# A change to a kernel

A Trainium2 kernel in raw Bass. Each change is traced through the code before it is run; then its result is given, and at the end why.

## The inputs

The reference program's inputs, by name, type and shape:

~~~text
x: float32 [8192, 128]
adj: float32 [8192, 8192]
L0_gnn_gcn_w: float32 [128, 128]
L0_gnn_gcn_b: float32 [128]
L0_gnn_ln_g: float32 [128]
L0_gnn_ln_b: float32 [128]
L0_gnn_w_in: float32 [128, 512]
L0_gnn_conv_w: float32 [256, 4]
L0_gnn_conv_b: float32 [256]
L0_gnn_w_xp: float32 [256, 40]
L0_gnn_w_dt: float32 [8, 256]
L0_gnn_b_dt: float32 [256]
L0_gnn_A_log: float32 [256, 16]
L0_gnn_D_skip: float32 [256]
L0_gnn_w_out: float32 [256, 128]
L0_ffn_W_ih: float32 [512, 128]
L0_ffn_W_hh: float32 [512, 128]
L0_ffn_b_ih: float32 [512]
L0_ffn_b_hh: float32 [512]
L0_ffn_W_lin: float32 [2, 128]
L0_ffn_b_lin: float32 [2]
L0_ffn_fw_att: float32 [1, 128]
L0_ffn_bw_att: float32 [1, 128]
~~~

## The kernel

This version passes the check below. Parts that the changes do not touch are left out, as marked.

~~~python
from contextlib import ExitStack
import numpy as np
import concourse.bass as bass
from concourse import mybir
N = 8192
D = 128
P = 128
CH = 512
NC = N // CH
BLK = N // P
PB = 4
PIECES = BLK // PB
RING = 4
XG = 16
GB = BLK // XG
DIRECT = NC - 3
DI = 256
HV = DI // P
DS = 16
TAPS = 4
HALO = TAPS - 1
DR = 8
BC = 2 * DS
XPW = 3 * BC + DR
SEG = 32
WARM = 32
NSEG = N // SEG
SPC = CH // SEG
HS = NSEG // 2
BG = 2
EPS = 1e-5
TOL = 2.0 ** -21
LN_EXP = "natural_log_exp_and_others"
PARTS = 3
WSIZE = dict(gcn=D, w_in=2 * DI, w_xp=HV * XPW, w_dt=DI, w_out=HV * D, w_ih=4 * D, w_hh=4 * D)
# ... lines 36 to 39 left out
WTOT = _o
VSIZE = dict(gcn_b=1, ln_g=1, ln_b=1, conv_b=HV, conv_w=HV * TAPS, b_dt=HV, d_skip=HV, fw=1, bw=1,
             a_log=HV * DS, w_lin=2, b_lin=2)
VOFF, _o = {}, 0
for _n, _s in VSIZE.items():
    VOFF[_n] = _o
    _o += _s
VTOT = _o
SHARED = [("gcn", 0.5, "pre"), ("cen", 1, "pre"), ("var", 2, "pre"), ("xc0", 4, "pre"), ("xc1", 4.5, "pre"),
          ("z0", 5.5, "pre"), ("z1", 6.5, "pre"), ("dbc", 9, "pre"), ("dt0", 10, "pre"), ("dt1", 10.5, "pre"),
          ("out", 11.5, "post"), ("pcen", 12.5, "post"), ("pvar", 13.5, "post")]
LATE = 4
O_SHARED = 9
POOL_HC = (1, 3, 8, 10)
C_LOAD = {0: 1, 2: 3, 6: 8, 8: 10}
PRE_STEPS = sum(s[2] == "pre" for s in SHARED)
POST_STEPS = sum(s[2] == "post" for s in SHARED)
def shared_index(step, k, pre, post):
    if isinstance(k, int):
        before = PRE_STEPS * (min(k, NC + 1) - 1) + POST_STEPS * max(0, k - 3)
    else:
        before = (PRE_STEPS + POST_STEPS) * k - (PRE_STEPS + 3 * POST_STEPS)
    names = [s[0] for s in SHARED if (pre and s[2] == "pre") or (post and s[2] == "post")]
    return before + names.index(step)
def drains(k):
    return isinstance(k, int) and k >= NC
def pvar_late(k):
    return 3 <= k < NC
def planned(k, s, stage):
    late = dict(pre=8, post=12)[stage]
    if not drains(k) or s < late:
        return s
    return None if s == late else s - 1
def wait(eng, sem, value):
    if not (isinstance(value, int) and value <= 0):
        eng.wait_ge(sem, value)
def hc_count(cs, n, on_pool):
    per = len(POOL_HC) if on_pool else DS - len(POOL_HC)
    if isinstance(cs, int) and cs >= NC - 2:
        assert on_pool
        return per * (NC - 2) + DS * (cs - (NC - 2)) + n + 1
    return per * cs + sum((m in POOL_HC) == on_pool for m in range(n + 1))
def late_row(cs, n):
    return DS * (cs - (NC - 2)) + n
def build(nc, adj_t, x_rows, x_t, weights, vectors, lstm_bias, out_t):
    F32, BF, I32 = mybir.dt.float32, mybir.dt.bfloat16, mybir.dt.int32
    ALU, ACT, AX = mybir.AluOpType, mybir.ActivationFunctionType, mybir.AxisListType
    x1_dram = nc.dram_tensor("x1_scratch", (NC, P, CH), F32, kind="Internal").ap()
    c_dram = nc.dram_tensor("c_scratch", (NC, DS, CH), F32, kind="Internal").ap()
    xl_dram = nc.dram_tensor("xl_scratch", (NC, P, CH), F32, kind="Internal").ap()
    ctx = ExitStack()
    with ctx:
        def sb(name, shape, dt=F32):
            return ctx.enter_context(nc.sbuf_tensor(name, shape, dt))
        def sem(name):
            return ctx.enter_context(nc.semaphore(name))
        xh = sb("xh", [P, (SEG + 1) * NSEG])
        xn = xh[:, 0:N].rearrange("p (b d) -> p b d", d=D)
        hs = xh[:, :].rearrange("p (t s) -> p t s", s=NSEG)
# ... lines 99 to 116 left out
        flag = sb("flag", [1, 1], I32)
        WORK = 29 * 1024 + 128
        work = sb("work", [P, WORK])
        at = [0]
        def carve(n):
            a = at[0]
            at[0] += n
            assert at[0] <= WORK, at[0]
            return work[:, a:a + n]
        def halves(ap):
            return ap.rearrange("p (h t) -> p h t", h=HV)
# ... lines 128 to 151 left out
        def by_token(ap):
            return ap.rearrange("p h (s t) -> p h s t", s=SPC)
        def by_step(ap):
            return ap.rearrange("p h (t s) -> p h s t", s=SPC)
# ... lines 156 to 159 left out
        final = carve(N).rearrange("p (c t) -> p c t", c=NC)
# ... lines 161 to 163 left out
        cum = [carve(NSEG) for _ in range(2)]
# ... lines 165 to 167 left out
        c_in = carve(NSEG)
        tg_c = carve(2 * NSEG)
        tg_c_half = tg_c.rearrange("p (k b s) -> p b k s", k=2, b=2)
        c_st = tg_c[:, NSEG:2 * NSEG]
# ... lines 172 to 176 left out
        alive = carve(1)
        passes = carve(1)
        wlin = carve(P)
        tie = carve(1)
        bw_total = carve(1)
        negfw = carve(1)
        fwbw = carve(1)
        inc = carve(1 + NSEG)
        assert at[0] <= pre_only
        k_seg = c_two[:, 0:NSEG]
        at[0] = pre_only
        o_in = [carve(N // BG).rearrange("p (c t) -> p c t", c=NC // BG) for _ in range(BG)]
        def by_chunk_seg(ap):
            return ap.rearrange("p (c s) -> p c s", s=SPC)
        def W(name, lo=0, hi=None):
            o = WOFF[name]
            return w_sb[:, o + lo:o + (WSIZE[name] if hi is None else hi)]
        def V(name, i=0):
            return v_sb[:, VOFF[name] + i:VOFF[name] + i + 1]
        bank = [ctx.enter_context(nc.psum_tensor(f"bank{i}", [P, CH], F32)) for i in range(8)]
        mixed, shared = bank[0], bank[2]
        da = [bank[1][:, :], bank[7][:, :]]
        y_bank = [bank[0], bank[6]]
        ident = xh[:, CH:CH + P]
        c_late = [xh[:, (2 + i) * CH:(3 + i) * CH] for i in range(LATE)]
        b_bank = [bank[3], bank[4]]
        c_bank = [bank[5], bank[6]]
        cell_gates = [[bank[0], bank[1]], [bank[2], bank[3]]]
        out_gate = [bank[4], bank[5]]
        l_bank = [bank[6], bank[7]]
        count_ps = bank[6][:, NSEG:NSEG + 1]
        o_bank = [bank[2]] * O_SHARED + [bank[i] for i in (7, 1, 3, 7, 6, 7, 6)]
        def sems(names):
            return [sem(n) for n in names.split()]
        consts_in, bias_loaded = sems("consts_in bias_loaded")
        consts_ready, sel_ready, init_done, fold_ready = sems("consts_ready sel_ready init_done fold_ready")
        folded, w_ih_ready, xl_one, xl_last, ones_stored = sems("folded w_ih_ready xl_one xl_last ones_stored")
        o_made, o_saved, o_read, o_placed = sems("o_made o_saved o_read o_placed")
        x_in = [sem(f"x_in{i}") for i in range(XG)]
        adj_in = [sem(f"adj_in{i}") for i in range(RING)]
        xt_in = [sem(f"xt_in{i}") for i in range(2)]
# ... lines 218 to 230 left out
        rem_dt, sum_dt, dt_ready, dtu_ready = sems("rem_dt sum_dt dt_ready dtu_ready")
        b_ready, c_ready, da_ready, dbu_done = sems("b_ready c_ready da_ready dbu_done")
        scan_done, state_saved, hc_done, y_added = sems("scan_done state_saved hc_done y_added")
        y_summed, ident_ready = sems("y_summed ident_ready")
        skip_ready, y_skip, y_ready = sems("skip_ready y_skip y_ready")
        y_half_sum, y_half, last_hc = sems("y_half_sum y_half last_hc")
        x1_stored, psq_ready, prstd_ready = sems("x1_stored psq_ready prstd_ready")
        xl_ready, xl_stored, xls_in = sems("xl_ready xl_stored xls_in")
        lstm_init, guess_ready, gates_ready = sems("lstm_init guess_ready gates_ready")
        out_gate_ready, sg_ready, ig_fc_ready = sems("out_gate_ready sg_ready ig_fc_ready")
        cell_ready, tc_ready, hid_ready = sems("cell_ready tc_ready hid_ready")
        agree_ready, agree_sum, flag_ready = sems("agree_ready agree_sum flag_ready")
        flag_seen, check_step = sems("flag_seen check_step")
        logit_ready, wsel_ready, cum_ready, h2_ready = sems("logit_ready wsel_ready cum_ready h2_ready")
        a_ready, e_ready, fin_ready, inc_ready = sems("a_ready e_ready fin_ready inc_ready")
        total_ready, k_ready, x1_in, out_ready, out_done = sems("total_ready k_ready x1_in out_ready out_done")
        block = ctx.enter_context(nc.Block())
        def iterations(step):
            def flags(k):
                return k < NC, 1 <= k <= NC, 2 <= k <= NC + 1, 3 <= k <= NC + 2
            for k in range(NC + 3):
                step(k, k % 2, *flags(k))
        def wait_hc(eng, cs, n):
            if n < 0:
                cs, n = cs - 1, n + DS
            if isinstance(cs, int) and cs < 0:
                return
            if n in POOL_HC or (isinstance(cs, int) and cs >= NC - 2):
                eng.wait_ge(pool_hc_done, hc_count(cs, n, True))
            else:
                eng.wait_ge(hc_done, hc_count(cs, n, False))
        def make_xl(eng, ops, k):
            eng.wait_ge(prstd_ready, k - 2)
            if isinstance(k, int) and k - 3 >= DIRECT:
                dest = xls[:, k - 3, :]
                eng.wait_ge(adj_used, PIECES * NC)
            else:
                dest = xlc
                wait(eng, xl_stored, 16 * (k - 3))
            ops.tensor_tensor(out=dest, in0=xd, in1=prs, op=ALU.mult).then_inc(xl_ready, 1)
            if isinstance(k, int) and k - 3 >= DIRECT:
                eng.wait_ge(xl_ready, k - 2)
                ops.memset(xls[0:1, k - 3, :], 1.0).then_inc(xl_last if k == NC + 2 else xl_one, 1)
        @block.sync
        def _(sp):
            def load_x(g):
                cols = slice(g * GB * D, (g + 1) * GB * D)
                sp.dma_start(xh[:, cols], x_rows[:, cols]).then_inc(x_in[g], 16)
            load_x(0)
            def load_rows():
                sp.wait_ge(ones_stored, 16)
                sp.wait_ge(xl_stored, 16 * DIRECT)
                sp.dma_start(xls[:, 0:DIRECT, :], xl_dram[0:DIRECT].rearrange("c p t -> p c t")).then_inc(xls_in, 16)
            def step(k, par, adj, pre, scan, post):
                if k == 2:
                    sp.wait_ge(consts_ready, 1)
                    sp.dma_start(xl_dram[0:DIRECT, 0, :].rearrange("c (r d) -> c r d", d=P),
                                 ones_w[0:DIRECT, :].unsqueeze(1).broadcast_to([DIRECT, CH // P, P])).then_inc(ones_stored, 16)
                if post:
                    wait(sp, x1_stored, 16 * (k - 4))
                    sp.dma_start(xt[1 - par], x_t[k - 3]).then_inc(xt_in[1 - par], 16)
                if scan and drains(k):
                    if k == NC:
                        sp.wait_ge(adj_used, PIECES * NC)
                    sp.wait_ge(c_stored, 16 * (k - 1))
                    if k == NC + 1:
                        load_rows()
                    for n in range(DS if k == NC else DS - 1):
                        i = late_row(k - 2, n)
                        if i == LATE:
                            sp.wait_ge(xl_ready, NC - 3)
                            sp.dma_start(xl_dram[NC - 4, 1:P, :], xlc[1:P, :]).then_inc(xl_stored, 16)
                        if i >= LATE:
                            sp.wait_ge(pool_hc_done, len(POOL_HC) * (NC - 2) + i - LATE + 1)
                        sp.dma_start(c_late[i % LATE], c_dram[k - 2, n:n + 1, :].broadcast_to([P, CH])).then_inc(c_late_in[i % LATE], 16)
                if adj:
                    for j in range(PIECES):
                        r = j % RING
                        if j == 6 and not (isinstance(k, int) and k < 4):
                            sp.wait_ge(xl_ready, k - 3)
                            sp.dma_start(xl_dram[k - 4, 1:P, :], xlc[1:P, :]).then_inc(xl_stored, 16)
                        wait(sp, adj_used, PIECES * k + (j - RING + 1))
                        sp.dma_start(ring[:, r * PB * CH:(r + 1) * PB * CH],
                                     adj_t[k, :, j * PB * CH:(j + 1) * PB * CH]).then_inc(adj_in[r], 16)
                        if isinstance(k, int) and k == 0:
                            if j + 1 < XG:
                                load_x(j + 1)
                            if j == PIECES - 1:
                                sp.dma_start(w_sb[:, :], weights).then_inc(consts_in, 16)
                                sp.dma_start(v_sb[:, :], vectors).then_inc(consts_in, 16)
            iterations(step)
            sp.wait_ge(x1_stored, 16 * NC)
            sp.wait_ge(xl_ready, NC)
            sp.dma_start(x1_all, x1_dram.rearrange("c p t -> p c t")).then_inc(x1_in, 16)
            for i in range(NC):
                sp.wait_ge(out_ready, i + 1)
                sp.dma_start(out_t[i], final[:, i, :]).then_inc(out_done, 16)
            sp.wait_ge(out_done, 16 * NC)
        @block.tensor
        def _(pe):
            def fold_bias():
                pe.wait_ge(fold_ready, 6)
                pe.wait_ge(bias_loaded, 16)
                nc.tensor.matmul(shared[:, :], less_first[:, :], W("w_ih"), start=True, stop=False)
                nc.tensor.matmul(shared[:, :], first_row[:, :], bias_rows, start=False, stop=True).then_inc(folded, 1)
                pe.wait_ge(w_ih_ready, 1)
            def step(k, par, adj, pre, scan, post):
# ... lines 338 to 383 left out
                def spread(bank_, ready, row, n, rows=bc_parts[par]):
                    nc.tensor.matmul(bank_[n % 2][:, :], sel[:, row * P:(row + 1) * P],
                                     rows[:, :], start=True, stop=True).then_inc(ready, 1)
                def spread_c(n):
                    if drains(k):
                        pe.wait_ge(hc_done, hc_count(NC - 3, DS - 1, False))
                    elif n in POOL_HC:
                        return
                    elif n >= 2:
                        wait(pe, hc_done, hc_count(cs, n - 2, False))
                    elif not (isinstance(cs, int) and cs == 0):
                        pe.wait_ge(hc_done, hc_count(cs - 1, DS + n - 2, False))
                    spread(c_bank, c_ready, DS + n, 0 if drains(k) else n)
# ... lines 397 to 409 left out
                def mid_slot(s):
                    shared_steps(s, 0.5)
                    if not drains(k):
                        spread_b(s)
# ... lines 414 to 439 left out
                def shared_steps(s, part):
                    for name, slot, stage in SHARED:
                        now = planned(k, s, stage)
                        if now is not None and slot == now + part and (pre if stage == "pre" else post):
                            if name != "pvar" or not pvar_late(k):
                                shared_step(name)
# ... lines 446 to 500 left out
            def inputs(t, b):
                return xls[:, b * (NC // 2):(b + 1) * (NC // 2), bass.ds(t * SPC, SPC)]
            def input_part(t, tau_par, b, alone=False):
                for q in range(3):
                    last = nc.tensor.matmul(cell_gates[b][tau_par][:, q * HS:(q + 1) * HS], W("w_ih", q * D, (q + 1) * D),
                                            inputs(t, b), start=(q == 0), stop=alone and q == 2, skip_group_check=True)
                if alone:
                    last.then_inc(gates_ready, 1)
            def o_alone(t, b):
                nc.tensor.matmul(out_gate[b][:, 0:HS], W("w_ih", 3 * D, 4 * D), inputs(t, b), start=True,
                                 stop=True).then_inc(out_gate_ready, 1)
            def out_part(t, b, placed):
                pe.wait_ge(o_placed, placed)
                nc.tensor.matmul(out_gate[b][:, 0:HS], W("w_hh", 3 * D, 4 * D), hs[:, t, b * HS:(b + 1) * HS],
                                 start=False, stop=True, skip_group_check=True).then_inc(out_gate_ready, 1)
            def o_late(c):
                if c < NC - 1:
                    pe.wait_ge(xl_one, c - DIRECT + 1)
                pe.wait_ge(o_saved, c - 1)
                nc.tensor.matmul(o_bank[c][:, :], W("w_ih", 3 * D, 4 * D), xls[:, c, :], start=True, stop=True).then_inc(o_made, 1)
            def hidden_part(t, tau_par, b, done, first=False):
                if not first:
                    pe.wait_ge(hid_ready, done)
                for q in range(3):
                    last = nc.tensor.matmul(cell_gates[b][tau_par][:, q * HS:(q + 1) * HS], W("w_hh", q * D, (q + 1) * D),
                                            hs[:, t, b * HS:(b + 1) * HS],
                                            start=False, stop=(q == 2), skip_group_check=True)
                last.then_inc(gates_ready, 1)
                out_part(t, b, done)
            def logits(u, q, earlier):
                pe.wait_ge(wsel_ready, earlier + u + 1)
                nc.tensor.matmul(l_bank[q][:, 0:NSEG], wlin, hs[:, u + 1, :], start=True, stop=True).then_inc(logit_ready, 1)
            def two_steps(t, done, first, last_pair, from_zero=False, earlier=None):
                for e in range(2):
                    for b in range(2):
                        if not (from_zero and e == 0):
                            hidden_part(t + e, e, b, done + 2 * (t + e) + (b - 1), first and e == 0)
                        if earlier is not None and b == 1 and not (first and e == 0):
                            logits(t + (e - 1), 1 - e, earlier)
                        if not (last_pair and e == 1):
                            input_part(t + e + 1, 1 - e, b)
            def run_steps(begin, done, from_zero=False, earlier=None):
                two_steps(begin, done, True, False, from_zero, earlier)
                with pe.Fori(begin + 2, SEG - 3, 2) as t:
                    two_steps(t, done, False, False, False, earlier)
                two_steps(SEG - 2, done, False, True, False, earlier)
# ... lines 547 to 552 left out
                else:
                    pe.wait_ge(xl_one, NC - DIRECT - 1)
                    pe.wait_ge(xl_last, 1)
                    input_part(SEG - WARM, 0, b, True)
                    o_alone(SEG - WARM, b)
                    o_late(NC - 1)
            run_steps(SEG - WARM, -2 * (SEG - WARM), from_zero=True)
            for b in range(2):
                input_part(0, 0, b)
            pe.wait_ge(guess_ready, 1)
            with pe.While(lambda: pe.snap(go_on)):
                pn = pe.snap(pass_no)
                run_steps(0, 2 * SEG * pn + 2 * WARM, earlier=SEG * pn)
                pe.wait_ge(hid_ready, 2 * SEG * pn + 2 * (WARM + SEG))
                logits(SEG - 1, 1, SEG * pn)
                pe.wait_ge(agree_ready, pn + 1)
                nc.tensor.matmul(count_ps, ones_w[:, :], agree, start=True, stop=True).then_inc(agree_sum, 1)
                for b in range(2):
                    input_part(0, 0, b)
                pe.wait_ge(flag_ready, pn + 1)
                pe.sem_inc(flag_seen, 1)
                pe.reg_load(go_on, flag[0:1, 0:1])
# ... lines 575 to 597 left out
                def written(name):
                    act.wait_ge(shared_written, shared_index(name, k, pre, post) + 1)
# ... lines 600 to 616 left out
                    def tap(i, dest):
                        for h in range(HV):
                            if i == 0:
                                last = nc.scalar.activation(dest[:, h, :], xc[q][:, h, i:i + CH], ACT.Identity,
                                                            bias=V("conv_b", h), scale=V("conv_w", h * TAPS + i))
                            else:
                                last = nc.scalar.activation(dest[:, h, :], xc[q][:, h, i:i + CH], ACT.Copy,
                                                            scale=V("conv_w", h * TAPS + i))
                        last.then_inc(tap_ready, 1)
# ... lines 626 to 690 left out
                def post_deviation(k, pre, post, parts=(0, 1)):
                    i = shared_index("pvar", k, pre, post)
                    if 0 in parts:
                        act.wait_ge(shared_written, i + 1)
                        nc.scalar.activation(prs, shared[:, :], ACT.Ln, bias=eps[:, :]).then_inc(shared_read, 1)
                    if 1 in parts:
                        act.wait_ge(shared_read, i + 1)
                        nc.scalar.activation(prs, prs, ACT.Exp, scale=-0.5).then_inc(prstd_ready, 1)
                def save_o(c):
                    act.wait_ge(o_made, c + 1)
                    if c == 0:
                        act.wait_ge(dtu_ready, NC)
                        act.wait_ge(c_stored, 16 * NC)
                    nc.scalar.activation(o_in[c // (NC // BG)][:, c % (NC // BG), :], o_bank[c][:, :], ACT.Copy).then_inc(o_saved, 1)
                def load_c(n):
                    i = POOL_HC.index(n)
                    b = (len(POOL_HC) * par + i) % 2
                    act.wait_ge(c_stored, 16 * (cs + 1))
                    wait(act, pool_hc_done, hc_count(cs, n, True) - 2)
                    act.dma_start(c_rows[b], c_dram[cs, n:n + 1, :].broadcast_to([P, CH])).then_inc(c_row_in[b], 16)
                def save_state(c, n):
                    act.wait_ge(scan_done, HV * DS * c + HV * (n + 1))
                    nc.scalar.activation(hstate[:, HV * n:HV * n + HV], hb[n % 2][:, :, CH - 1],
                                         ACT.Copy).then_inc(state_saved, 1)
# ... lines 715 to 756 left out
            def save_o_late(c):
                act.wait_ge(o_made, c + 1)
                nc.scalar.activation(o_in[1][:, c - NC // BG, :], o_bank[c][:, :], ACT.Copy).then_inc(o_saved, 1)
            def place_o(t, b):
                nc.scalar.activation(out_gate[b][:, 0:HS], o_in[b][:, :, bass.ds(t * SPC, SPC)], ACT.Copy).then_inc(o_placed, 1)
            def cell_step(t, e, done, following, opening=False):
                for b in range(2):
                    act.wait_ge(gates_ready, done + b + 1)
                    g = cell_gates[b][e]
                    nc.scalar.activation(tg_c_half[:, b, 0, :], g[:, 2 * HS:3 * HS], ACT.Tanh)
                    nc.scalar.activation(g[:, 0:2 * HS], g[:, 0:2 * HS], ACT.Sigmoid).then_inc(sg_ready, 1)
                    act.wait_ge(out_gate_ready, done + b + 1)
                    nc.scalar.activation(sg[b], out_gate[b][:, 0:HS], ACT.Sigmoid).then_inc(o_read, 1)
                    if opening:
                        if b == 1:
                            save_o_late(NC - 2)
                            save_o_late(NC - 1)
                        act.wait_ge(o_saved, NC // BG if b == 0 else NC)
                    act.wait_ge(o_read, done + b + 1)
                    place_o(following, b)
                    act.wait_ge(cell_ready, done + b + 1)
                    nc.scalar.activation(tc[b], c_st[:, b * HS:(b + 1) * HS], ACT.Tanh).then_inc(tc_ready, 1)
            def double(u, q, earlier):
                act.wait_ge(a_ready, earlier + u + 1)
                nc.scalar.activation(h2[q], hs[:, u + 1, :], ACT.Copy, scale=2.0).then_inc(h2_ready, 1)
# ... lines 782 to 810 left out
        def _(pool):
# ... lines 812 to 833 left out
            def step(k, par, adj, pre, scan, post):
                cs, q = k - 2, 1 - par
                def add_tap(s):
                    i = s - 4
                    pool.wait_ge(tap_ready, TAPS * (k - 1) + (i + 1))
                    if i > 1:
                        pool.wait_ge(tap_done, HALO * (k - 1) + (i - 1))
                    nc.gpsimd.tensor_tensor(out=wd, in0=wd, in1=(wa, wb, wc)[i - 1], op=ALU.add).then_inc(tap_done, 1)
# ... lines 842 to 866 left out
                def make_dtu():
                    pool.wait_ge(dt_ready, k)
                    nc.gpsimd.tensor_tensor(out=dtu[q], in0=dt[q], in1=u[q], op=ALU.mult).then_inc(dtu_ready, 1)
                def post_part(s):
                    if s == 0 and not drains(k):
                        pool.wait_ge(y_added, (DS - 1) * (k - 2))
                        pool.wait_ge(skip_ready, k - 2)
                        nc.gpsimd.tensor_tensor(out=yv, in0=yv, in1=acc, op=ALU.add).then_inc(y_skip, 1)
                        if pvar_late(k - 1):
                            make_xl(pool, nc.gpsimd, k - 1)
                        gate_y()
                def gate_y():
                    pool.wait_ge(y_skip, k - 2)
                    pool.wait_ge(sz_ready, k - 2)
                    nc.gpsimd.tensor_tensor(out=by_step(yp), in0=by_token(yv), in1=by_token(sz[q]), op=ALU.mult).then_inc(y_ready, 1)
                def add(n):
                    wait_hc(pool, cs, n)
                    if n == 1:
                        wait_hc(pool, cs, 0)
                    if n > 1:
                        pool.wait_ge(y_added, (DS - 1) * cs + (n - 1))
                    nc.gpsimd.tensor_tensor(out=acc, in0=hc[0] if n == 1 else acc, in1=hc[n % 2],
                                            op=ALU.add).then_inc(y_added, 1)
# ... lines 890 to 910 left out
                if drains(k) and k == NC:
                    pool.wait_ge(adj_used, PIECES * NC)
                    nc.gpsimd.memset(ident, 0.0).then_inc(ident_ready, 1)
                    pool.wait_ge(ident_ready, 1)
                    nc.gpsimd.affine_select(out=ident, in_=ident, compare_op=ALU.not_equal, fill=1.0, base=0,
# ... lines 916 to 948 left out
            pool.reg_mov(go_on, 1)
            pool.sem_inc(a_ready, 2)
            pool.wait_ge(x1_in, 16)
            with pool.While(lambda: pool.snap(go_on)):
                pn = pool.snap(pass_no)
                with pool.Fori(0, SEG - 1, 2) as t:
                    for e in range(2):
                        cols = bass.ds((t + e) * SPC, SPC)
                        pool.wait_ge(h2_ready, SEG * pn + (t + e + 1))
                        nc.gpsimd.tensor_tensor(out=final[:, :, cols], in0=by_chunk_seg(h2[e]), in1=x1_all[:, :, cols],
                                                op=ALU.add).then_inc(a_ready, 1)
                pool.wait_ge(flag_ready, pn + 1)
                pool.sem_inc(flag_seen, 1)
                pool.reg_load(go_on, flag[0:1, 0:1])
                pool.reg_add(pass_no, pass_no, 1)
        @block.vector
        def _(dve):
            nc.vector.memset(mean_w[:, :], 1.0 / D)
            nc.vector.memset(eps[:, :], EPS)
            nc.vector.memset(less_one[:, :], -1.0)
            nc.vector.memset(hstate[:, :], 0.0)
            nc.vector.memset(xc[0][:, :, 0:HALO], 0.0).then_inc(halo_ready, 1)
            nc.vector.memset(ones_w[:, :], 1.0).then_inc(consts_ready, 1)
            def blocks(g):
                return slice(GB * g, GB * g + GB)
            def spread(k, g):
                return stat[:, k, blocks(g)].unsqueeze(2).broadcast_to([P, GB, D])
            def centre(g):
                dve.wait_ge(x_in[g], 16)
                nc.vector.reduce_sum(stat[:, 0, blocks(g)], xn[:, blocks(g), :], axis=AX.X).then_inc(row_sum, 1)
                dve.wait_ge(row_sum, g + 1)
                nc.vector.tensor_scalar(stat[:, 0, blocks(g)], stat[:, 0, blocks(g)], 1.0 / D, None, ALU.mult).then_inc(row_mean, 1)
                dve.wait_ge(row_mean, g + 1)
                nc.vector.tensor_tensor(out=xn[:, blocks(g), :], in0=xn[:, blocks(g), :], in1=spread(0, g),
                                        op=ALU.subtract).then_inc(row_centred, 1)
            centre(0)
            for g in range(XG):
# ... lines 986 to 990 left out
                nc.vector.tensor_tensor(out=xn[:, blocks(g), :], in0=xn[:, blocks(g), :], in1=spread(3, g),
                                        op=ALU.mult).then_inc(xn_ready, 1)
                if g == 0:
                    centre(1)
            dve.wait_ge(init_done, 1)
            nc.vector.tensor_scalar(a_neg[:, :], a_neg[:, :], -1.0, None, ALU.mult).then_inc(init_done, 1)
            n = [0]
            def link(ins):
                n[0] += 1
                ins.then_inc(check_step, 1)
                dve.wait_ge(check_step, n[0])
            def step(k, par, adj, pre, scan, post):
                cs, q = k - 2, 1 - par
                def written(name):
                    dve.wait_ge(shared_written, shared_index(name, k, pre, post) + 1)
# ... lines 1006 to 1035 left out
                def both(ap):
                    return ap[:, :].unsqueeze(1).broadcast_to([P, HV, CH])
                def make_dbu(n):
                    dve.wait_ge(b_ready, DS * cs + n + 1)
                    wait(dve, scan_done, HV * (DS * cs + n - 1) if isinstance(cs, int) else HV * DS * cs + HV * (n - 1))
                    nc.vector.tensor_tensor(out=dbu[n % 2], in0=dtu[par], in1=both(b_bank[n % 2]),
                                            op=ALU.mult).then_inc(dbu_done, 1)
                def make_hc(n):
                    dve.wait_ge(c_ready, hc_count(cs, n, False))
                    dve.wait_ge(scan_done, HV * DS * cs + HV * (n + 1))
                    wait(dve, y_added, (DS - 1) * cs + (max(n - 2, 1) if n >= 2 else n - 1))
                    nc.vector.tensor_tensor(out=hc[n % 2], in0=hb[n % 2], in1=both(c_bank[n % 2]),
                                            op=ALU.mult).then_inc(hc_done, 1)
                def make_last_hc():
                    n = DS - 1
                    dve.wait_ge(c_ready, hc_count(NC - 3, n, False) + 1)
                    dve.wait_ge(scan_done, HV * DS * cs + HV * (n + 1))
                    dve.wait_ge(y_summed, DS * (cs - (NC - 2)) + (n - 1))
                    nc.vector.tensor_tensor(out=hc[n % 2], in0=hb[n % 2], in1=both(c_bank[0]), op=ALU.mult).then_inc(last_hc, 1)
                def after_scan(n):
                    if not drains(k) and n not in POOL_HC:
                        make_hc(n)
                    if k == NC + 1 and n == DS - 1:
                        make_last_hc()
# ... lines 1060 to 1075 left out
                for s in range(16):
# ... lines 1077 to 1086 left out
                    for h in range(HV):
# ... lines 1088 to 1092 left out
                        nc.vector.tensor_tensor_scan(hb[s % 2][:, h, :], da[h], dbu[s % 2][:, h, :],
                                                     hstate[:, HV * s + h:HV * s + h + 1],
                                                     ALU.mult, ALU.add).then_inc(scan_done, 1)
                    if s >= 1:
                        after_scan(s - 1)
# ... lines 1098 to 1106 left out
            checks = 6
            def cell_step(t, e, done, between=None):
                for b in range(2):
                    seg = slice(b * HS, (b + 1) * HS)
                    dve.wait_ge(sg_ready, done + b + 1)
                    nc.vector.tensor_tensor(out=ig_fc[b].rearrange("p (k s) -> p k s", k=2),
                                            in0=cell_gates[b][e][:, 0:2 * HS].rearrange("p (k s) -> p k s", k=2),
                                            in1=tg_c_half[:, b], op=ALU.mult).then_inc(ig_fc_ready, 1)
                    dve.wait_ge(ig_fc_ready, done + b + 1)
                    nc.vector.tensor_tensor(out=c_st[:, seg], in0=ig_fc[b][:, 0:HS], in1=ig_fc[b][:, HS:2 * HS],
                                            op=ALU.add).then_inc(cell_ready, 1)
                    if between is not None:
                        between[2 * b]()
                    dve.wait_ge(tc_ready, done + b + 1)
                    nc.vector.tensor_tensor(out=hs[:, t + 1, seg], in0=sg[b], in1=tc[b],
                                            op=ALU.mult).then_inc(hid_ready, 1)
                    if between is not None:
                        between[2 * b + 1]()
            with dve.Fori(SEG - WARM, SEG - 1, 2) as t:
                for e in range(2):
                    cell_step(t + e, e, 2 * (t + e) - 2 * (SEG - WARM))
            dve.wait_ge(hid_ready, 2 * WARM)
            nc.vector.tensor_copy(hs[:, 0, 1:NSEG], hs[:, SEG, 0:NSEG - 1])
            link(nc.vector.tensor_copy(c_in[:, 1:NSEG], c_st[:, 0:NSEG - 1]))
            nc.vector.tensor_copy(c_st, c_in).then_inc(guess_ready, 1)
            dve.sem_inc(wsel_ready, 2)
            dve.wait_ge(x1_stored, 16 * NC)
            dve.wait_ge(guess_ready, 1)
            links_before = n[0]
            with dve.While(lambda: dve.snap(go_on)):
                pn = dve.snap(pass_no)
                hid_base = 2 * SEG * pn + 2 * WARM
                done = SEG * pn
                def select(u, q):
                    dve.wait_ge(logit_ready, done + u + 1)
                    nc.vector.scalar_tensor_tensor(out=wsel[q], in0=l_bank[q][:, 0:NSEG], scalar=tie, in1=hs[:, u + 1, :],
                                                   op0=ALU.is_gt, op1=ALU.mult).then_inc(wsel_ready, 1)
                def accumulate(u, q):
                    dve.wait_ge(wsel_ready, done + u + 3)
                    nc.vector.tensor_tensor(out=cum[q], in0=cum[1 - q], in1=wsel[q], op=ALU.add).then_inc(cum_ready, 1)
                def own_term(u, q):
                    cols = bass.ds(u * SPC, SPC)
                    dve.wait_ge(a_ready, done + u + 3)
                    nc.vector.scalar_tensor_tensor(out=final[:, :, cols], in0=by_chunk_seg(wsel[q]), scalar=negfw,
                                                   in1=final[:, :, cols], op0=ALU.mult, op1=ALU.add).then_inc(e_ready, 1)
                def sum_term(u, q):
                    cols = bass.ds(u * SPC, SPC)
                    dve.wait_ge(e_ready, done + u + 1)
                    dve.wait_ge(cum_ready, SEG * pn + pn + u + 2)
                    nc.vector.scalar_tensor_tensor(out=final[:, :, cols], in0=by_chunk_seg(cum[q]), scalar=fwbw,
                                                   in1=final[:, :, cols], op0=ALU.mult, op1=ALU.add).then_inc(fin_ready, 1)
                def side(u, q):
                    return [lambda: select(u, q), lambda: accumulate(u, q), lambda: own_term(u, q), lambda: sum_term(u, q)]
                base = checks * pn + links_before
                k = [0]
                def then(ins):
                    k[0] += 1
                    ins.then_inc(check_step, 1)
                    dve.wait_ge(check_step, base + k[0])
                nc.vector.memset(cum[1], 0.0).then_inc(cum_ready, 1)
                cell_step(0, 0, hid_base)
                cell_step(1, 1, hid_base + 2)
                then(nc.vector.tensor_tensor(out=c_tol, in0=c_in[:, 1:NSEG], in1=c_in[:, 1:NSEG], op=ALU.mult))
                nc.vector.tensor_scalar(c_tol, c_tol, 1.0, TOL * TOL, ALU.max, ALU.mult)
                with dve.Fori(2, SEG - 1, 2) as t:
                    for e in range(2):
                        cell_step(t + e, e, hid_base + 2 * (t + e), side(t + (e - 2), e))
                dve.wait_ge(hid_ready, hid_base + 2 * SEG)
                E = NSEG - 1
                nc.vector.tensor_tensor(out=diff[:, E:2 * E], in0=c_st[:, 0:E], in1=c_in[:, 1:NSEG], op=ALU.subtract)
                then(nc.vector.tensor_tensor(out=diff[:, 0:E], in0=hs[:, SEG, 0:E], in1=hs[:, 0, 1:NSEG], op=ALU.subtract))
                then(nc.vector.tensor_tensor(out=diff, in0=diff, in1=diff, op=ALU.mult))
                nc.vector.tensor_tensor(out=diff[:, E:2 * E], in0=diff[:, E:2 * E], in1=c_tol, op=ALU.is_le)
                then(nc.vector.tensor_scalar(diff[:, 0:E], diff[:, 0:E], TOL * TOL, None, ALU.is_le))
                nc.vector.reduce_sum(agree, diff, axis=AX.X).then_inc(agree_ready, 1)
                nc.vector.tensor_copy(hs[:, 0, 1:NSEG], hs[:, SEG, 0:E])
                then(nc.vector.tensor_scalar(passes, passes, 1.0, None, ALU.add))
                nc.vector.tensor_scalar(alive, passes, float(NSEG), None, ALU.is_lt)
                then(nc.vector.tensor_copy(c_in[:, 1:NSEG], c_st[:, 0:E]))
                nc.vector.tensor_copy(c_st, c_in)
                dve.wait_ge(agree_sum, pn + 1)
                nc.vector.scalar_tensor_tensor(out=flag[:, :], in0=count_ps[0:1, :], scalar=float(2 * E * P),
                                               in1=alive[0:1, :], op0=ALU.is_lt, op1=ALU.mult).then_inc(flag_ready, 1)
                for last in (SEG - 2, SEG - 1):
                    for part in side(last, last % 2):
                        part()
                nc.vector.tensor_tensor_scan(inc[:, 1:1 + NSEG], cum[1], cum[1], inc[:, 0:1], ALU.add,
                                             ALU.bypass).then_inc(inc_ready, 1)
                dve.wait_ge(inc_ready, pn + 1)
                nc.vector.tensor_tensor(out=bw_total, in0=inc[:, NSEG:1 + NSEG], in1=V("bw"), op=ALU.mult).then_inc(total_ready, 1)
                dve.wait_ge(total_ready, pn + 1)
                nc.vector.tensor_scalar(k_seg, inc[:, 0:NSEG], fwbw, bw_total, ALU.mult, ALU.add).then_inc(k_ready, 1)
                dve.wait_ge(k_ready, pn + 1)
                dve.wait_ge(fin_ready, SEG * pn + SEG)
                dve.wait_ge(flag_ready, pn + 1)
                dve.sem_inc(flag_seen, 1)
                dve.reg_load(go_on, flag[0:1, 0:1])
                assert k[0] == checks
                dve.reg_add(pass_no, pass_no, 1)
            for i in range(NC):
                o = final[:, i, :].rearrange("p (t s) -> p t s", s=SPC)
                add = k_seg[:, i * SPC:(i + 1) * SPC].unsqueeze(1).broadcast_to([P, SEG, SPC])
                nc.vector.tensor_tensor(out=o, in0=o, in1=add, op=ALU.add).then_inc(out_ready, 1)
_INS = ["adj_t", "x_rows", "x_t", "weights", "vectors", "lstm_bias"]
def kernel(**inputs):
    import concourse.bacc as bacc
    from concourse.bass_utils import run_bass_kernel_spmd
    a = {k: np.asarray(v) for k, v in inputs.items()}
    g, f = "L0_gnn_", "L0_ffn_"
    x, adj = a["x"], a["adj"]
    def by_half(v):
        v = v.reshape(HV, P, -1)
        return np.concatenate([v[h] for h in range(HV)], axis=1)
    w_xp = a[g + "w_xp"]
    w_xp = np.concatenate([w_xp[:, DR:]] * PARTS + [w_xp[:, :DR]], axis=1)
    w_dt = np.zeros((P, DI), np.float32)
    w_dt[PARTS * BC:XPW] = a[g + "w_dt"]
    weights = np.concatenate([a[g + "gcn_w"], a[g + "w_in"], by_half(w_xp), w_dt, by_half(a[g + "w_out"]),
                              a[f + "W_ih"].T, a[f + "W_hh"].T], axis=1)
    def col(v):
        return v.reshape(P, 1)
    vectors = np.concatenate([col(a[g + "gcn_b"]), col(a[g + "ln_g"]), col(a[g + "ln_b"]), by_half(a[g + "conv_b"]),
                              by_half(a[g + "conv_w"]), by_half(a[g + "b_dt"]), by_half(a[g + "D_skip"]),
                              col(a[f + "fw_att"]), col(a[f + "bw_att"]), by_half(a[g + "A_log"]),
                              a[f + "W_lin"].T, np.broadcast_to(a[f + "b_lin"], (P, 2))], axis=1)
    arrays = dict(
        adj_t=adj.reshape(NC, CH, P, BLK).transpose(0, 2, 3, 1).reshape(NC, P, BLK * CH),
        x_rows=x.reshape(P, BLK * D),
        x_t=x.reshape(NC, SPC, SEG, D).transpose(0, 3, 2, 1).reshape(NC, D, CH),
        weights=weights, vectors=vectors,
        lstm_bias=np.stack([a[f + "b_ih"], a[f + "b_hh"]]),
    )
    arrays = {k: np.ascontiguousarray(v) for k, v in arrays.items()}
    nc = bacc.Bacc("TRN2", target_bir_lowering=False, num_devices=1)
    args = [nc.dram_tensor(n, arrays[n].shape, mybir.dt.from_np(arrays[n].dtype), kind="ExternalInput").ap() for n in _INS]
    out = nc.dram_tensor("out_t", (NC, P, CH), mybir.dt.float32, kind="ExternalOutput").ap()
    build(nc, *args, out)
    r = run_bass_kernel_spmd(nc, [arrays], core_ids=[0])
    out_t = r.results[0]["out_t"].reshape(NC, D, SEG, SPC).transpose(0, 3, 2, 1)
    return np.ascontiguousarray(out_t.reshape(N, D))
~~~

## The check

Each version is built for the chip and then run in the instruction-level simulator with its race detector on. The run must end, and the outputs must be finite and agree with the reference within bounds. A version can fail by a data race, a semaphore race, a deadlock, NaN or inf, wrong values, a read of memory that it has not written, or a refusal by the build. The simulator fills memory that was never written with NaN and refuses most reads of bytes that still belong to an earlier tile.

## Change 1, to the kernel above

~~~diff
--- before.py
+++ after.py
@@ -49,6 +49,9 @@
           ("z0", 5.5, "pre"), ("z1", 6.5, "pre"), ("dbc", 9, "pre"), ("dt0", 10, "pre"), ("dt1", 10.5, "pre"),
           ("out", 11.5, "post"), ("pcen", 12.5, "post"), ("pvar", 13.5, "post")]
 LATE = 4
+POOL_OUT = (11, 12, 13, 14, 15)
+DVE_OUT = tuple(i for i in range(NC) if i not in POOL_OUT)
+OUT_ORDER = (0, 1, 11, 2, 3, 12, 4, 5, 13, 6, 7, 14, 8, 9, 15, 10)
 O_SHARED = 9
 POOL_HC = (1, 3, 8, 10)
 C_LOAD = {0: 1, 2: 3, 6: 8, 8: 10}
@@ -186,6 +189,9 @@
         k_seg = c_two[:, 0:NSEG]
         at[0] = pre_only
         o_in = [carve(N // BG).rearrange("p (c t) -> p c t", c=NC // BG) for _ in range(BG)]
+        def last_sum(i, k):
+            return (final[:, i, :].rearrange("p (t s) -> p t s", s=SPC),
+                    k[:, i * SPC:(i + 1) * SPC].unsqueeze(1).broadcast_to([P, SEG, SPC]))
         def by_chunk_seg(ap):
             return ap.rearrange("p (c s) -> p c s", s=SPC)
         def W(name, lo=0, hi=None):
@@ -205,6 +211,7 @@
         out_gate = [bank[4], bank[5]]
         l_bank = [bank[6], bank[7]]
         count_ps = bank[6][:, NSEG:NSEG + 1]
+        k_bank = bank[7][:, NSEG:2 * NSEG]
         o_bank = [bank[2]] * O_SHARED + [bank[i] for i in (7, 1, 3, 7, 6, 7, 6)]
         def sems(names):
             return [sem(n) for n in names.split()]
@@ -237,13 +244,13 @@
         x1_stored, psq_ready, prstd_ready = sems("x1_stored psq_ready prstd_ready")
         xl_ready, xl_stored, xls_in = sems("xl_ready xl_stored xls_in")
         lstm_init, guess_ready, gates_ready = sems("lstm_init guess_ready gates_ready")
-        out_gate_ready, sg_ready, ig_fc_ready = sems("out_gate_ready sg_ready ig_fc_ready")
+        out_gate_ready, sg_ready, ig_fc_ready, k_placed = sems("out_gate_ready sg_ready ig_fc_ready k_placed")
         cell_ready, tc_ready, hid_ready = sems("cell_ready tc_ready hid_ready")
         agree_ready, agree_sum, flag_ready = sems("agree_ready agree_sum flag_ready")
         flag_seen, check_step = sems("flag_seen check_step")
         logit_ready, wsel_ready, cum_ready, h2_ready = sems("logit_ready wsel_ready cum_ready h2_ready")
         a_ready, e_ready, fin_ready, inc_ready = sems("a_ready e_ready fin_ready inc_ready")
-        total_ready, k_ready, x1_in, out_ready, out_done = sems("total_ready k_ready x1_in out_ready out_done")
+        total_ready, k_ready, x1_in, out_ready, out_pool, out_done = sems("total_ready k_ready x1_in out_ready out_pool out_done")
         block = ctx.enter_context(nc.Block())
         def iterations(step):
             def flags(k):
@@ -322,10 +329,26 @@
             sp.wait_ge(x1_stored, 16 * NC)
             sp.wait_ge(xl_ready, NC)
             sp.dma_start(x1_all, x1_dram.rearrange("c p t -> p c t")).then_inc(x1_in, 16)
-            for i in range(NC):
-                sp.wait_ge(out_ready, i + 1)
-                sp.dma_start(out_t[i], final[:, i, :]).then_inc(out_done, 16)
-            sp.wait_ge(out_done, 16 * NC)
+            sp.sem_inc(out_done, 16)
+            pass_no = sp.alloc_register("sp_pass")
+            go_on = sp.alloc_register("sp_go")
+            sp.reg_mov(pass_no, 0)
+            sp.reg_mov(go_on, 1)
+            with sp.While(lambda: sp.snap(go_on)):
+                pn = sp.snap(pass_no)
+                for i in OUT_ORDER:
+                    if i == OUT_ORDER[-1]:
+                        sp.wait_ge(flag_ready, pn + 1)
+                        sp.sem_inc(flag_seen, 1)
+                        sp.reg_load(go_on, flag[0:1, 0:1])
+                    if i in POOL_OUT:
+                        sp.wait_ge(out_pool, len(POOL_OUT) * pn + (POOL_OUT.index(i) + 1))
+                    else:
+                        sp.wait_ge(out_ready, len(DVE_OUT) * pn + (DVE_OUT.index(i) + 1))
+                    sp.dma_start(out_t[i], final[:, i, :]).then_inc(out_done, 16)
+                sp.wait_ge(out_done, 16 * NC * pn + (16 * NC + 16))
+                sp.sem_inc(flag_seen, 1)
+                sp.reg_add(pass_no, pass_no, 1)
         @block.tensor
         def _(pe):
             def fold_bias():
@@ -559,9 +582,9 @@
             run_steps(SEG - WARM, -2 * (SEG - WARM), from_zero=True)
             for b in range(2):
                 input_part(0, 0, b)
-            pe.wait_ge(guess_ready, 1)
             with pe.While(lambda: pe.snap(go_on)):
                 pn = pe.snap(pass_no)
+                pe.wait_ge(guess_ready, pn + 1)
                 run_steps(0, 2 * SEG * pn + 2 * WARM, earlier=SEG * pn)
                 pe.wait_ge(hid_ready, 2 * SEG * pn + 2 * (WARM + SEG))
                 logits(SEG - 1, 1, SEG * pn)
@@ -955,8 +978,14 @@
                     for e in range(2):
                         cols = bass.ds((t + e) * SPC, SPC)
                         pool.wait_ge(h2_ready, SEG * pn + (t + e + 1))
+                        pool.wait_ge(out_done, 16 * NC * pn + 16)
                         nc.gpsimd.tensor_tensor(out=final[:, :, cols], in0=by_chunk_seg(h2[e]), in1=x1_all[:, :, cols],
                                                 op=ALU.add).then_inc(a_ready, 1)
+                pool.wait_ge(k_ready, pn + 1)
+                pool.wait_ge(fin_ready, SEG * pn + SEG)
+                for i in POOL_OUT:
+                    o, add = last_sum(i, k_seg)
+                    nc.gpsimd.tensor_tensor(out=o, in0=o, in1=add, op=ALU.add).then_inc(out_pool, 1)
                 pool.wait_ge(flag_ready, pn + 1)
                 pool.sem_inc(flag_seen, 1)
                 pool.reg_load(go_on, flag[0:1, 0:1])
@@ -1125,13 +1154,8 @@
             with dve.Fori(SEG - WARM, SEG - 1, 2) as t:
                 for e in range(2):
                     cell_step(t + e, e, 2 * (t + e) - 2 * (SEG - WARM))
-            dve.wait_ge(hid_ready, 2 * WARM)
-            nc.vector.tensor_copy(hs[:, 0, 1:NSEG], hs[:, SEG, 0:NSEG - 1])
-            link(nc.vector.tensor_copy(c_in[:, 1:NSEG], c_st[:, 0:NSEG - 1]))
-            nc.vector.tensor_copy(c_st, c_in).then_inc(guess_ready, 1)
             dve.sem_inc(wsel_ready, 2)
             dve.wait_ge(x1_stored, 16 * NC)
-            dve.wait_ge(guess_ready, 1)
             links_before = n[0]
             with dve.While(lambda: dve.snap(go_on)):
                 pn = dve.snap(pass_no)
@@ -1163,6 +1187,14 @@
                     k[0] += 1
                     ins.then_inc(check_step, 1)
                     dve.wait_ge(check_step, base + k[0])
+                E = NSEG - 1
+                dve.wait_ge(hid_ready, hid_base)
+                nc.vector.tensor_copy(hs[:, 0, 1:NSEG], hs[:, SEG, 0:E])
+                then(nc.vector.tensor_copy(c_in[:, 1:NSEG], c_st[:, 0:E]))
+                nc.vector.tensor_copy(c_st, c_in).then_inc(guess_ready, 1)
+                dve.wait_ge(guess_ready, pn + 1)
+                then(nc.vector.tensor_scalar(passes, passes, 1.0, None, ALU.add))
+                nc.vector.tensor_scalar(alive, passes, float(NSEG), None, ALU.is_lt)
                 nc.vector.memset(cum[1], 0.0).then_inc(cum_ready, 1)
                 cell_step(0, 0, hid_base)
                 cell_step(1, 1, hid_base + 2)
@@ -1172,41 +1204,40 @@
                     for e in range(2):
                         cell_step(t + e, e, hid_base + 2 * (t + e), side(t + (e - 2), e))
                 dve.wait_ge(hid_ready, hid_base + 2 * SEG)
-                E = NSEG - 1
+                select(SEG - 2, 0)
                 nc.vector.tensor_tensor(out=diff[:, E:2 * E], in0=c_st[:, 0:E], in1=c_in[:, 1:NSEG], op=ALU.subtract)
                 then(nc.vector.tensor_tensor(out=diff[:, 0:E], in0=hs[:, SEG, 0:E], in1=hs[:, 0, 1:NSEG], op=ALU.subtract))
+                select(SEG - 1, 1)
                 then(nc.vector.tensor_tensor(out=diff, in0=diff, in1=diff, op=ALU.mult))
                 nc.vector.tensor_tensor(out=diff[:, E:2 * E], in0=diff[:, E:2 * E], in1=c_tol, op=ALU.is_le)
                 then(nc.vector.tensor_scalar(diff[:, 0:E], diff[:, 0:E], TOL * TOL, None, ALU.is_le))
                 nc.vector.reduce_sum(agree, diff, axis=AX.X).then_inc(agree_ready, 1)
-                nc.vector.tensor_copy(hs[:, 0, 1:NSEG], hs[:, SEG, 0:E])
-                then(nc.vector.tensor_scalar(passes, passes, 1.0, None, ALU.add))
-                nc.vector.tensor_scalar(alive, passes, float(NSEG), None, ALU.is_lt)
-                then(nc.vector.tensor_copy(c_in[:, 1:NSEG], c_st[:, 0:E]))
-                nc.vector.tensor_copy(c_st, c_in)
+                for last in (SEG - 2, SEG - 1):
+                    accumulate(last, last % 2)
+                nc.vector.tensor_tensor_scan(inc[:, 1:1 + NSEG], cum[1], cum[1], inc[:, 0:1], ALU.add,
+                                             ALU.bypass).then_inc(inc_ready, 1)
+                own_term(SEG - 2, 0)
+                own_term(SEG - 1, 1)
+                dve.wait_ge(inc_ready, pn + 1)
+                nc.vector.tensor_tensor(out=bw_total, in0=inc[:, NSEG:1 + NSEG], in1=V("bw"), op=ALU.mult).then_inc(total_ready, 1)
+                sum_term(SEG - 2, 0)
+                sum_term(SEG - 1, 1)
                 dve.wait_ge(agree_sum, pn + 1)
                 nc.vector.scalar_tensor_tensor(out=flag[:, :], in0=count_ps[0:1, :], scalar=float(2 * E * P),
                                                in1=alive[0:1, :], op0=ALU.is_lt, op1=ALU.mult).then_inc(flag_ready, 1)
-                for last in (SEG - 2, SEG - 1):
-                    for part in side(last, last % 2):
-                        part()
-                nc.vector.tensor_tensor_scan(inc[:, 1:1 + NSEG], cum[1], cum[1], inc[:, 0:1], ALU.add,
-                                             ALU.bypass).then_inc(inc_ready, 1)
-                dve.wait_ge(inc_ready, pn + 1)
-                nc.vector.tensor_tensor(out=bw_total, in0=inc[:, NSEG:1 + NSEG], in1=V("bw"), op=ALU.mult).then_inc(total_ready, 1)
                 dve.wait_ge(total_ready, pn + 1)
                 nc.vector.tensor_scalar(k_seg, inc[:, 0:NSEG], fwbw, bw_total, ALU.mult, ALU.add).then_inc(k_ready, 1)
-                dve.wait_ge(k_ready, pn + 1)
+                nc.vector.tensor_scalar(k_bank, inc[:, 0:NSEG], fwbw, bw_total, ALU.mult, ALU.add).then_inc(k_placed, 1)
+                dve.wait_ge(k_placed, pn + 1)
                 dve.wait_ge(fin_ready, SEG * pn + SEG)
+                for i in DVE_OUT:
+                    o, add = last_sum(i, k_bank)
+                    nc.vector.tensor_tensor(out=o, in0=o, in1=add, op=ALU.add).then_inc(out_ready, 1)
                 dve.wait_ge(flag_ready, pn + 1)
                 dve.sem_inc(flag_seen, 1)
                 dve.reg_load(go_on, flag[0:1, 0:1])
                 assert k[0] == checks
                 dve.reg_add(pass_no, pass_no, 1)
-            for i in range(NC):
-                o = final[:, i, :].rearrange("p (t s) -> p t s", s=SPC)
-                add = k_seg[:, i * SPC:(i + 1) * SPC].unsqueeze(1).broadcast_to([P, SEG, SPC])
-                nc.vector.tensor_tensor(out=o, in0=o, in1=add, op=ALU.add).then_inc(out_ready, 1)
 _INS = ["adj_t", "x_rows", "x_t", "weights", "vectors", "lstm_bias"]
 def kernel(**inputs):
     import concourse.bacc as bacc
~~~

### Trace

1. The diff in order.
 - Constants: `POOL_OUT`, `DVE_OUT`, `OUT_ORDER`.
 - `last_sum(i, k)`: a view of chunk i of `final`, plus a broadcast of 16 columns of k.
 - `k_bank = bank[7][:, NSEG:2 * NSEG]`.
 - Semaphores `k_placed` and `out_pool`.
 - SP: output DMAs move into a While with `out_done`, `flag_ready` and a `flag` load.
 - PE: the `guess_ready` wait moves into the loop as `pn + 1`.
 - Pool: a new `out_done` wait, then last sums for 5 chunks.
 - DVE before the loop: the guess copies and the wait after them are removed.
 - DVE loop start: the copies of `hs[:, 0]`, `c_in`, `c_st`, `passes` and `alive` are placed here.
 - DVE loop end: select, accumulate, scan, own, sum, flag, k and last sums are reordered.

2. Output indices. `DVE_OUT` is 0..10 (11 entries) and `POOL_OUT` is 11..15 (5). `OUT_ORDER` holds 16 distinct values, each class ascending. In pass 0, chunk 0 needs `out_ready` 1, chunk 11 needs `out_pool` 1 and chunk 10 needs `out_ready` 11. In pass 1 these become 12, 6 and 22. The counts match the increments.

3. `out_done`. SP adds 16 before the loop, so Pool's pass 0 wait of 16 is met by that alone, because every output DMA needs `final`, which Pool has yet to write. Pass 0 adds 16 * 16 = 256, giving 272. Pool in pass 1 waits for 256 + 16 = 272, and SP waits for the same number before its next pass. Only the full sum is awaited, so the Trainium skill's warning about DMAs sharing one semaphore (a partial count does not say which has landed) does not bite. `out_t[i]` rewritten in pass 1 is ordered behind pass 0 by SP's own wait.

4. Can DVE overwrite `flag` in pass 1 before SP has loaded it in pass 0? SP loads before issuing chunk 10's DMA. Pool's first pass 1 write needs all 272, DVE's `own_term` needs Pool's `a_ready`, and the flag write follows `own_term(SEG - 2, 0)`. The chain holds. The same chain guards `k_seg` against Pool's reads, since SP needs `out_pool` before the DMAs of chunks 11 to 15.

5. The guess block. In pass 0 `hid_base` is 64, equal to the old `2 * WARM`. PE starts `run_steps` only at `guess_ready` 1, then 2 in pass 1. Could PE still be reading `hs[:, 0]` of the prior pass when the copy starts? Hidden parts of t = 0 precede the gates on which step 0's `hid_ready` depends, so those reads are over. ACT's reads of `c_st` are closed by `tc_ready`. `then` is called for `c_in`, `passes`, `c_tol`, the hidden difference, the square and the `is_le`: six, equal to `checks = 6`. `c_in` to `c_st` is separated by `then`; `passes` to `alive` likewise.

6. PSUM. `k_bank` is columns 256..511 of bank 7, beside `l_bank[1]` in 0..255; both fit the 2 KiB bank. PE's last write there in a pass is `logits(SEG - 1, 1, ...)`, awaited by `select(SEG - 1, 1)` before `k_bank` is written. The next `logits` into bank 7 needs hidden states that DVE produces after its last sums. `k_bank` is fp32 and is one PSUM input with `o` in SBUF, legal on DVE. Pool reads `k_seg` in SBUF, as GpSimd must. `count_ps` in bank 6 is written only after `agree_ready`, behind `select(SEG - 2, 0)`. No bank conflict appears.

7. Select counts. `wsel_ready` starts at 2. In pass 0 `select(30, 0)` raises it to 33 and `select(31, 1)` to 34. PE's `logits(31)` needs 32, given by `select(29)`; no cycle. `wsel[1]` of u = 29 was consumed before: `sum_term(29)` waited for `e_ready` 30.

8. Accumulate counts. The new lines are:
 `for last in (SEG - 2, SEG - 1): accumulate(last, last % 2)`
 and `accumulate` is `dve.wait_ge(wsel_ready, done + u + 3)` then `out=cum[q], in0=cum[1 - q], in1=wsel[q]`, incrementing `cum_ready`.
 u = 30: waits `wsel_ready` 33, writes `cum[0]` from `cum[1]`. Its input came from u = 29, whose `sum_term` waited for `cum_ready` 31, so that read is ordered.
 u = 31: waits `wsel_ready` 34, reads `cum[0]`, writes `cum[1]`.
 Does anything between them await the write of `cum[0]`? The value 34 came from `select(31, 1)`, which was issued before the square of `diff`, well ahead of `accumulate(30)`. It says nothing about `accumulate(30)`, whose own signal is `cum_ready` 32. No wait on 32 stands here.

9. The removed form ran `side(last, ...)` in full: select, accumulate, own, sum. There `sum_term(30)` waited for `cum_ready` 32 before `accumulate(31)` issued, and `sum_term(31)` waited for 33 before the scan. Both waits went with the old order.

10. Next neighbour: `nc.vector.tensor_tensor_scan(inc[:, 1:1 + NSEG], cum[1], cum[1], ...)` follows `accumulate(31)` directly and reads the `cum[1]` it wrote. No `cum_ready` 33 wait precedes it. The first later wait on `cum_ready` is in `sum_term(SEG - 2, 0)`, for 32, after both reads.

11. Can issue order on DVE close this? The Trainium skill's VectorE page states that DRAIN does not make a same-engine read-after-write safe without a semaphore: stale tails were measured for a consecutive pair. The pairs here are consecutive with overlapping 256-column operands. The surrounding code self-waits for exactly this: `ig_fc_ready`, `e_ready`, `inc_ready`, `total_ready`. The two reads are unordered against their writes in every pass.

12. Remaining places. `own_term(30)` and `own_term(31)` touch different columns of `final`, and each `sum_term` waits on `e_ready`. `bw_total` waits `inc_ready`; k waits `total_ready`. `k_placed` orders DVE's last sums after the write, and `fin_ready` 32 orders them after `sum_term`. Pool waits `k_ready` and `fin_ready`, and its chunks are disjoint from DVE's. `alive` is long finished before the flag write. The ACT loop is left out and its printed helpers keep their counts.

13. Weighing. No hang, bounds error or illegal operand was found. The fault met first is the read of `cum[0]` by `accumulate(SEG - 1)` in pass 0, followed by the scan's read of `cum[1]`, both lacking a `cum_ready` wait. It holds on every schedule, so a race detector should report it before any value comparison. The forecast is a data race.

Verdict before the run: it fails with a data race (chance of passing: 10 in 100).

### Result

The version failed with a data race.

~~~text
RaceCondition: Single-core race (core 0)
READ(work) without proper synchronization with prior op WRITE(work) which is DVE instruction #1595, but this READ is only synchronized with DVE instructions through #1593.
Prior Instruction I-13113 : DVE TensorTensor wait:S[wsel_ready]>=R[DVE_tmp_13110] out=[dt.float32@work_set+16896:[[29824, 128], [1, 256]]] in=[dt.float32@work_set+17152:[[29824, 128], [1, 256]], dt.float32@work_set+16384:[[29824, 128], [1, 256]]] op=AluOpType.add  update:S[cum_ready]++1
Current Instruction I-13117 : DVE TensorTensor wait:S[wsel_ready]>=R[DVE_tmp_13114] out=[dt.float32@work_set+17152:[[29824, 128], [1, 256]]] in=[dt.float32@work_set+16896:[[29824, 128], [1, 256]], dt.float32@work_set+16640:[[29824, 128], [1, 256]]] op=AluOpType.add  update:S[cum_ready]++1
~~~

## Trying a fix

Steps 8 to 10 found this fault. DVE instruction #1595, I-13113, is `accumulate(SEG - 2, 0)` writing `cum[0]` at 16896; I-13117 is `accumulate(SEG - 1, 1)` reading it, synchronized only through #1593. A repair needs `cum_ready` 32 there and 33 before the scan, plus 33 per pass.

~~~diff
--- before.py
+++ after.py
@@ -1215,4 +1215,5 @@
                 for last in (SEG - 2, SEG - 1):
                     accumulate(last, last % 2)
+                    dve.wait_ge(cum_ready, SEG * pn + pn + last + 2)
                 nc.vector.tensor_tensor_scan(inc[:, 1:1 + NSEG], cum[1], cum[1], inc[:, 0:1], ALU.add,
                                              ALU.bypass).then_inc(inc_ready, 1)
~~~

The memset and 32 accumulates raise `cum_ready` by 33 a pass, so the waits come to 32 and 33 in pass 0 and to 65 and 66 in pass 1. Each is met by the instruction just issued, so they add no deadlock. They order both the next accumulate and the scan. What remains is a hidden fault: `own_term` now precedes the flag write, and the ACT loop and the storage behind `k_seg`, `c_tol` and `diff` are not printed. Chance of passing: 82 in 100.

The patched version passed the check.

The run confirms that the two added waits clear the reported read and that no further fault shows in the simulator; the patched version was not run on a chip. The patch cures the fault and keeps the whole reordering. It gives up only the overlap of each of these two sums with the DVE instruction that needs it. The later `cum_ready` waits in `sum_term` become redundant for the last two steps. The printed lines show no other place to mend.

## Why change 1 failed

The deciding rule is on the Trainium skill's VectorE page: the DRAIN does not make a same-engine read-after-write safe without a semaphore. The page measured stale tails for a `tensor_copy` directly after its writer. No DVE instruction separates this pair either, but its reader starts at the first column and not in the tail, so that measurement does not show whether a chip would return stale values here (not run). Before the change, the `cum_ready` waits inside `sum_term` protected both reads.

The trace in hindsight. The forecast of a data race was right. Step 8 decided it by noting that `wsel_ready` 34 "says nothing about `accumulate(30)`". Steps 9 and 11 hold too.

Step 10's second fault, the scan's read of `cum[1]`, is not named by the message, which reports one pair. The patched version orders that read as well. Its pass in the simulator also supports steps 2 to 7 on the output semaphores, `k_bank` and the moved guess block. Step 12 rightly marked the ACT loop as left out.

To carry over. When calls on VectorE are regrouped from per-item order into per-kind order, list the completion waits that sat inside the calls moved away. Then check that each producer and its consumer still have between them a wait or an explicit drain that shows that the producer has finished.
